# A change to a kernel

A Trainium2 kernel in raw Bass. Each change is traced through the code before it is run; then its result is given, and at the end why.

## The inputs

The reference program's inputs, by name, type and shape:

~~~text
x: float32 [4096, 64]
adj: int32 [4096, 4096]
L0_gnn_W: float32 [64, 64]
L0_gnn_a: float32 [128, 1]
L1_gnn_weight_w: float32 [64, 64]
L1_gnn_weight_a: float32 [128, 1]
L1_gnn_bias: float32 [64]
L2_gnn_W: float32 [64, 64]
L2_gnn_a: float32 [128, 1]
L3_gnn_W: float32 [64, 64]
L3_gnn_a: float32 [128, 1]
~~~

## The kernel

This version passes the check below. Parts that the changes do not touch are left out, as marked.

~~~python
from contextlib import ExitStack
import numpy as np
import concourse.bass as bass
from concourse import mybir
ALU = mybir.AluOpType
ACT = mybir.ActivationFunctionType
AX = mybir.AxisListType.X
F32 = mybir.dt.float32
F16 = mybir.dt.float16
BF16 = mybir.dt.bfloat16
I32 = mybir.dt.int32
P = 128
N = 4096
F = 64
TILES = N // P
LAYERS = 4
ALPHA = [0.2, 0.01, 0.2, 0.01]
# ... lines 18 to 22 left out
BITS = 16
WORDS = N // BITS
WORDS_C = P // BITS
TCOL = F
# ... lines 27 to 33 stand in the diff
MAXR = max(ROOM)
TILE_OF_CHUNK = [k for k in range(TILES) for _ in range(CHUNKS[k])]
# ... lines 36 to 46 stand in the diff
SEG = 4
SEGS = []
for _k in range(TILES):
    for _c in range(0, CHUNKS[_k], SEG):
        SEGS.append((_k, _c, min(SEG, CHUNKS[_k] - _c)))
NSEG = len(SEGS)
SEG0 = [min(q for q in range(NSEG) if SEGS[q][0] == k) for k in range(TILES)]
SEGN = [sum(1 for s in SEGS if s[0] == k) for k in range(TILES)]
# ... lines 55 to 63 stand in the diff
    return k if 0 <= k < TILES else None
def segs(k):
    return () if k is None else range(SEG0[k], SEG0[k] + SEGN[k])
# ... lines 67 to 79 stand in the diff
        def bank(name):
            return ctx.enter_context(nc.psum_tensor(name, [P, 512], F32))
# ... lines 82 to 118 stand in the diff
        nbr = sb("nbr", [P, MAXB], F32)
        nbrh = sb("nbrh", [P, 2, MAXB + BMAX], F16)
        deg = sb("deg", [P, TILES], F32)
        degb = sb("degb", [P, BMAX], BF16)
# ... lines 123 to 127 left out
        penalty = sb("penalty", [P, NCH * P], BF16)
        rank = sb("rank", [P, 2, MAXBC], F32)
        pick = sb("pick", [P, 2, 512], F32)
        picked = sb("picked", [P, 2, MAXBC], F32)
        index = sb("index", [P, NCH], I32)
# ... lines 133 to 139 stand in the diff
            "p (r n) -> p r n", r=RING)
        slots_t = arena[:, 2, :].bitcast(F32).rearrange("p (r n) -> p r n", r=TRING)
        dense_t = sb("dense_t", [P, SEG * P], F32)
        seg_max = sb("seg_max", [P, NSEG], F32)
        seg_sum = sb("seg_sum", [P, NSEG], F32)
# ... lines 145 to 150 left out
        lone_rows = arena[:, 3, 0:TILES * F].bitcast(F32).rearrange("p (k f) -> p k f", k=TILES)
        stats = sb("stats", [P, GROUP, 6], F32)
        mean_var = sb("mean_var", [P, 2, GROUP, 2], F32)
        stat = sb("stat", [P, 2, GROUP], F32)
# ... lines 155 to 169 stand in the diff
        wa_done = sem("wa_done")
        wx_copied = sem("wx_copied")
        dve = sem("dve")
# ... lines 173 to 182 left out
        word_made = sem("word_made")
        word_turned = sem("word_turned")
# ... lines 185 to 196 left out
        xt_copied = sem("xt_copied")
        wh_made = sem("wh_made")
        wh_copied = sem("wh_copied")
# ... lines 200 to 203 left out
        score_made = sem("score_made")
        slope_made = sem("slope_made")
        sloped = sem("sloped")
        masked = sem("masked")
        max_made = sem("max_made")
        exped = sem("exped")
        turned = sem("turned")
        turned_copied = sem("turned_copied")
# ... lines 212 to 220 left out
        stored = sem("stored")
# ... lines 222 to 234 left out
        d_elow = sem("d_elow")
        d_var = sem("d_var")
        d_ln = sem("d_ln")
# ... lines 238 to 256 stand in the diff
                for l in range(LAYERS):
                    for g in range(GROUPS):
                        if l < LAYERS - 1:
                            n = (l + 1) * GROUPS + g
                            sp.wait_ge(wh_copied, n + 1)
                            sp.dma_start(tab_v[l + 1][:, g * GROUP:(g + 1) * GROUP, :],
# ... lines 263 to 269 stand in the diff
            with sp.Else():
                for l in range(LAYERS):
                    with sp.Fori(0, TILES) as k:
# ... lines 273 to 279 stand in the diff
        def _(pool):
            def slot_rows(b):
                k0, n = BATCHES[b]
# ... lines 283 to 285 left out
                for k in range(k0, k0 + n):
                    at, w = (BASE[k] - BASE[k0]) * P, CHUNKS[k] * P
                    pool.wait_ge(signed, k + 1)
                    nc.gpsimd.tensor_tensor(inrow[:, at:at + w], begun[:, at:at + w], ended[:, at:at + w],
                                            ALU.subtract).then_inc(slots_made, 1)
            def columns(b):
                k0, n = BATCHES[b]
# ... lines 293 to 304 stand in the diff
                    pool.indirect_dma_start(
                        out=xg[:, c, :], out_offset=None, in_=table[l][:, :],
                        in_offset=bass.IndirectOffsetOnAxis(ap=index[:, c:c + 1], axis=0),
# ... lines 308 to 313 left out
            pool.wait_ge(loaded, 16 * NLOAD)
# ... lines 315 to 329 left out
            with pool.If(over_flag == 0):
                for l in range(1, LAYERS):
                    pool.wait_ge(written, 16 * (1 + l * GROUPS))
                    for k in range(TILES):
                        if k % GROUP == 0:
                            pool.wait_ge(aggregated, (l - 1) * NSEG + GROUP_END[k // GROUP])
                        gather(l, k)
            with pool.Else():
                for k in range(TILES):
                    pool.wait_ge(gathered[k], 16 * CHUNKS[k])
        @block.tensor
# ... lines 341 to 363 stand in the diff
                if l >= 1:
# ... lines 365 to 371 stand in the diff
                pe.wait_ge(mask_made, k + 1)
                if k >= CODE_BANKS:
                    pe.wait_ge(codes_read, k - CODE_BANKS + 1)
                codes = codes_ps[k % CODE_BANKS]
                w = WORDS_C + 1
                nc.tensor.matmul(codes[:, 0:TILES * w], ones_b[0:3, :], fix[:, :], start=True, stop=False)
# ... lines 378 to 385 left out
            def lists(b):
# ... lines 387 to 390 left out
                for j, (c0, nb) in enumerate(pieces(b)):
# ... lines 392 to 394 left out
                    for c in range(c0, c0 + nb):
                        k = TILE_OF_CHUNK[BASE[k0] + c]
                        t = nc.tensor.matmul(list_ps[q % 2][:, (c - c0) * w:(c - c0 + 1) * w],
                                             inrow[:, c * P:(c + 1) * P],
                                             nbrh[:, b % 2, (k - k0) * w:(k - k0 + 1) * w], start=True, stop=True)
                    t.then_inc(list_made, 1)
            for b in range(len(BATCHES) + 1):
                if b < len(BATCHES):
# ... lines 403 to 408 stand in the diff
                    first_slots(b)
                if b >= 1:
                    lists(b - 1)
            pe.wait_ge(over_made, 1)
            nc.tensor.matmul(off_ps[:, 0:1], ones[:, :], over_sum[:, :], start=True, stop=True).then_inc(over_summed, 1)
            pe.wait_ge(flag_made, 1)
            over_flag = pe.value_load(flag[0:1, 0:1], min_val=0, max_val=1)
            with pe.If(over_flag == 0):
                def spread(l, q):
# ... lines 418 to 431 stand in the diff
                    k, c0, m = SEGS[q]
                    n = l * NSEG + q
                    pe.wait_ge(exped, n + 1)
                    if n >= 2:
                        pe.wait_ge(turned_copied, n - 1)
                    for c in range(m):
                        t = nc.tensor.transpose(turned_ps[n % 2][:, c * P:(c + 1) * P],
                                                score[:, n % RING, c * P:(c + 1) * P], ident[:, :])
                    t.then_inc(turned, 1)
                def aggregate(l, q):
                    k, c0, m = SEGS[q]
                    n = l * NSEG + q
                    ng = l * GROUPS + k // GROUP
                    if k % GROUP == 0 and c0 == 0 and ng >= 2:
                        pe.wait_ge(agg_read, ng - 1)
                    pe.wait_ge(turned_copied, n + 1)
# ... lines 448 to 453 left out
                for l in range(LAYERS):
                    sum_rows(l)
                    for i in range(ROUNDS):
# ... lines 457 to 460 left out
                        if g is not None and l < LAYERS - 1:
                            pe.wait_ge(x_made, l * GROUPS + g + 1)
# ... lines 463 to 465 left out
                        k = tile_of("aggregate", i)
                        for q in segs(k):
                            aggregate(l, q)
                        k = tile_of("turn", i)
                        for q in segs(k):
                            turn(l, q)
                        k = tile_of("spread", i)
                        for q in segs(k):
                            spread(l, q)
            with pe.Else():
                for l in range(LAYERS):
# ... lines 477 to 481 left out
                    pe.wait_ge(wh_copied, (l + 1) * GROUPS)
                    for k in range(TILES):
# ... lines 484 to 486 left out
                        nc.tensor.transpose(banks[2 + n % 2][:, 0:P], tcol_wide(wh[:, k, TCOL:TCOL + 1]),
                                            ident[:, :]).then_inc(d_trow, 1)
# ... lines 489 to 504 left out
        def _(sc):
            def copy_wh(n, g):
                sc.wait_ge(wh_made, n + 1)
                nc.scalar.copy(wh[:, g * GROUP:(g + 1) * GROUP, :],
                               wh_ps[:, 0:GROUP * WX].rearrange("p (j f) -> p j f", j=GROUP)).then_inc(wh_copied, 1)
            def copy_xt(n):
                sc.wait_ge(xt_made, n + 1)
                if n >= 2:
                    sc.wait_ge(wh_made, n - 1)
                nc.scalar.copy(xt[:, n % 2, :], xt_ps[0:F, :]).then_inc(xt_copied, 1)
            def estimate_rstd(h, n, asked, logged, answered, count):
                sc.wait_ge(asked, count)
                nc.scalar.activation(rstd[:, h, 0:n], var[:, h, 0:n], ACT.Ln).then_inc(logged, 1)
                sc.wait_ge(logged, count)
# ... lines 519 to 535 stand in the diff
                nc.scalar.copy(wt[:, :], xt_ps[0:F, 0:F]).then_inc(wt_copied, 1)
            def make_mask(k):
                sc.wait_ge(adj_loaded[k % 3], 16 * (k // 3 + 1))
                if k >= 2:
                    sc.wait_ge(codes_made, k - 1)
                nc.scalar.activation(masks[:, k % 2, :], arena[:, k % 3, :], ACT.Sign, bias=half[:, :]).then_inc(mask_made, 1)
# ... lines 542 to 547 stand in the diff
                    at = (BASE[k] - BASE[k0]) * P
                    w = CHUNKS[k] * P
                    nc.scalar.activation(begun[:, at:at + w], slot_row[:, 0:w], ACT.Sign, bias=from_start[:, k:k + 1])
                    nc.scalar.activation(ended[:, at:at + w], slot_row[:, 0:w], ACT.Sign,
                                         bias=from_end[:, k:k + 1]).then_inc(signed, 1)
            for b in range(len(BATCHES) + 1):
                if b < len(BATCHES):
                    k0, n = BATCHES[b]
                    for k in range(k0, k0 + n):
# ... lines 557 to 559 left out
                        if k == GROUPS:
                            sc.wait_ge(wh_copied, GROUPS)
                            sc.dma_start(tab_v[0], wh[:, :, :]).then_inc(written, 16)
                if b >= 1:
                    slot_signs(b - 1)
            sc.wait_ge(flag_made, 1)
            over_flag = sc.value_load(flag[0:1, 0:1], min_val=0, max_val=1)
            with sc.If(over_flag == 0):
                def slope(l, q):
                    k, c0, m = SEGS[q]
                    n = l * NSEG + q
                    sc.wait_ge(score_made, n + 1)
                    if n >= RING:
# ... lines 573 to 579 stand in the diff
                    n = l * NSEG + q
                    sc.wait_ge(max_made, l * TILES + k + 1)
                    s = score[:, n % RING, 0:m * P]
                    nc.scalar.activation(s, s, ACT.Exp, bias=neg_max[:, k:k + 1],
                                         accum_out=seg_sum[:, q:q + 1]).then_inc(exped, 1)
                def copy_turned(l, q):
                    k, c0, m = SEGS[q]
                    n = l * NSEG + q
                    sc.wait_ge(turned, n + 1)
                    if n >= TRING:
                        sc.wait_ge(aggregated, n - TRING + 1)
                    nc.scalar.copy(slots_t[:, n % TRING, 0:m * P], turned_ps[n % 2][:, 0:m * P]).then_inc(turned_copied, 1)
                def elu_part(l, g):
                    sc.wait_ge(agg_read, l * GROUPS + g + 1)
                    nc.scalar.activation(elow[:, g % 2, :, :], num[:, g % 2, :, :], ACT.Exp).then_inc(elow_made, 1)
                for l in range(LAYERS):
                    for i in range(ROUNDS):
                        for q in segs(tile_of("copy_turned", i)):
                            copy_turned(l, q)
                        for q in segs(tile_of("slope", i)):
                            slope(l, q)
                        for q in segs(tile_of("exp", i)):
# ... lines 602 to 614 left out
            with sc.Else():
                e = 0
                for l in range(LAYERS):
# ... lines 618 to 620 left out
                    for k in range(TILES):
                        n = l * TILES + k
                        sc.wait_ge(d_trow, n + 1)
                        nc.scalar.copy(arena[:, 3, k * P:(k + 1) * P].bitcast(F32),
                                       banks[2 + n % 2][:, 0:P]).then_inc(d_trow_copied, 1)
                    z = arena[:, 2, :].bitcast(F32)
                    sc.wait_ge(d_trow_copied, (l + 1) * TILES)
                    sc.wait_ge(d_slope, l + 1)
                    with sc.Fori(0, TILES) as k:
                        sc.wait_ge(d_x, l * TILES + k + 1)
                        nc.scalar.activation(z, arena[:, 3, :].bitcast(F32), ACT.Identity,
                                             bias=sloped_own[:, bass.ds(k, 1)], scale=ALPHA[l]).then_inc(d_z, 1)
                        sc.wait_ge(d_max, l * TILES + k + 1)
                        nc.scalar.activation(z, arena[:, 1, :].bitcast(F32), ACT.Exp, bias=neg_max[:, 0:1],
                                             accum_out=seg_sum[:, 0:1]).then_inc(d_exp, 1)
                        for c4 in range(TILES // 4):
                            sc.wait_ge(d_turned, (l * TILES + k) * (TILES // 4) + c4 + 1)
                            nc.scalar.copy(dense_t[:, :], turned_ps[0][:, :]).then_inc(d_turned_copied, 1)
                        sc.wait_ge(d_low, l * TILES + k + 1)
# ... lines 640 to 642 left out
        def _(v):
# ... lines 644 to 646 left out
                ins.then_inc(dve, 1)
                v.wait_ge(dve, steps[0])
            def copy_wh(n, g):
# ... lines 650 to 655 stand in the diff
                t = nc.vector.tensor_copy(dst[:, :], src[:, :])
            t.then_inc(cast_made, 1)
            for l in range(LAYERS):
# ... lines 659 to 665 stand in the diff
                    if at[1] > 0:
                        v.wait_ge(*at)
            def done(ins, j=None, signal=None):
                signal = signal or dve
                if signal is dve:
                    steps[0] += 1
                    count = steps[0]
# ... lines 673 to 679 stand in the diff
                both = codes_ps[k % CODE_BANKS][:, 0:TILES * (WORDS_C + 1)].rearrange("p (c w) -> p c w", w=WORDS_C + 1)
                words = both[:, :, 0:WORDS_C]
                found = top[:, j * room:j * room + 8]
                done(nc.vector.max(out=found, in_=words), j)
                done(nc.vector.tensor_reduce(deg[:, k:k + 1], both[:, :, WORDS_C], AX, ALU.add), j,
# ... lines 685 to 689 left out
            def top_rounds(n, room, dst, buf, width, first=0):
                cur = 0
                for r in range(first, room // 8):
                    for j in range(n):
                        at = j * room + 8 * r
                        ready(j)
                        done(nc.vector.max(out=dst[:, at:at + 8], in_=buf(cur, j)), j)
                    if r < room // 8 - 1:
                        for j in range(n):
                            at = j * room + 8 * r
                            ready(j)
                            done(nc.vector.match_replace(out=buf(1 - cur, j), in_to_replace=dst[:, at:at + 8],
                                                         in_values=buf(cur, j), imm_value=0.0), j)
                        cur = 1 - cur
            def list_neighbours(b):
                k0, n = BATCHES[b]
                room = ROOM[k0]
                places = n * room
                ready()
                done(nc.vector.tensor_copy(degb[:, 0:n], deg[:, k0:k0 + n]), None, deg_made)
                top_rounds(n, room, top, lambda cur, j: key[:, cur, j, :], WORDS, first=1)
# ... lines 711 to 718 stand in the diff
                                             bit_mask[:, :].unsqueeze(1).broadcast_to(wide), ALU.bitwise_and))
                if b >= 1:
                    pick_neighbours(b - 1)
                v.wait_ge(off_made, b + 1)
                start, end = from_start[:, k0:k0 + n], from_end[:, k0:k0 + n]
                nc.vector.tensor_scalar(start, off_ps[:, 0:n], -1.0, 0.5, ALU.mult, ALU.add).then_inc(starts_made, 1)
                v.wait_ge(starts_made, b + 1)
                nc.vector.tensor_tensor(end, start, deg[:, k0:k0 + n], ALU.subtract).then_inc(ends_made, 1)
                lists_h = nbrh[:, b % 2, 0:n * (room + 1)].rearrange("p (t r) -> p t r", r=room + 1)
                nc.vector.tensor_scalar(lists_h[:, :, room], off_ps[:, 0:n], 0.5, 8.0 * CENTER, ALU.mult, ALU.min)
                ready()
                v.wait_ge(col_made, b + 1)
# ... lines 731 to 738 stand in the diff
            def pick_neighbours(b):
                k0, n = BATCHES[b]
                room = ROOM[k0]
                v.wait_ge(slots_made, k0 + n)
                nc.vector.tensor_scalar(penalty[:, BASE[k0] * P:BASE[k0 + n] * P],
                                        inrow[:, 0:(BASE[k0 + n] - BASE[k0]) * P], 2.0, -MASKED / 2,
                                        ALU.subtract, ALU.mult).then_inc(penalty_made, 1)
                for i, (c0, nb) in enumerate(pieces(b)):
                    q = PIECE0[b] + i
                    h = q % 2
                    c1 = BASE[k0] + c0
                    v.wait_ge(list_made, q + 1)
                    lists = list_ps[h][:, 0:nb * (room + 1)].rearrange("p (c r) -> p c r", r=room + 1)
                    shape = [P, nb, room]
# ... lines 753 to 757 left out
                    nc.vector.tensor_tensor(pk, pk, lists[:, :, 0:room], ALU.mult).then_inc(list_read, 1)
                    v.wait_ge(list_read, q + 1)
                    link(nc.vector.tensor_reduce(picked[:, h, 0:nb], pk, AX, ALU.add))
                    t = nc.vector.tensor_scalar(index[:, c1:c1 + nb], picked[:, h, 0:nb], float(CENTER), None, ALU.add)
                t.then_inc(index_made, 1)
            for b, (k0, n) in enumerate(BATCHES):
                for k in range(k0, k0 + n):
# ... lines 765 to 770 stand in the diff
            link(nc.vector.tensor_scalar(lonely[:, :], deg[:, :], 0.0, None, ALU.is_equal))
            link(nc.vector.tensor_tensor(over[:, 0, :], deg[:, :], limits[:, 0, :], ALU.is_gt))
            link(nc.vector.tensor_tensor(over[:, 1, :], from_end[:, :], limits[:, 1, :], ALU.is_lt))
            nc.vector.tensor_reduce(over_sum[:, :], over[:, :, :].rearrange("p a b -> p (a b)"), AX,
                                    ALU.add).then_inc(over_made, 1)
            v.wait_ge(over_summed, 1)
            nc.vector.tensor_scalar(flag[0:1, 0:1], off_ps[0:1, 0:1], 0.0, None, ALU.is_gt).then_inc(flag_made, 1)
            v.wait_ge(flag_made, 1)
            over_flag = v.value_load(flag[0:1, 0:1], min_val=0, max_val=1)
            def center(link, h, n, asked):
                wide = [P, n, F]
# ... lines 782 to 787 left out
                nc.vector.tensor_scalar(var[:, h, 0:n], st, 1.0 / F, EPS, ALU.mult, ALU.add).then_inc(asked, 1)
# ... lines 789 to 796 left out
            with v.If(over_flag == 0):
                def slope(l, g):
                    k = g * GROUP
                    nc.vector.tensor_scalar(sloped_own[:, k:k + GROUP], wh[:, k:k + GROUP, SCOL], ALPHA[l] - 1.0, None,
                                            ALU.mult).then_inc(slope_made, 1)
                def mask_scores(l, k):
                    for q in segs(k):
                        _, c0, m = SEGS[q]
# ... lines 805 to 811 stand in the diff
                    v.wait_ge(masked, l * NSEG + q + SEGN[k])
                    rm = seg_max[:, q:q + 1]
                    if SEGN[k] > 1:
                        rm = row_max[:, k:k + 1]
                        link(nc.vector.tensor_reduce(rm, seg_max[:, q:q + SEGN[k]], AX, ALU.max))
                    nc.vector.tensor_scalar(neg_max[:, k:k + 1], rm, FLOOR, -1.0, ALU.max, ALU.mult).then_inc(max_made, 1)
                def combine(l, g):
                    k0, h = g * GROUP, g % 2
                    y = num[:, h, :, :]
                    v.wait_ge(aggregated, l * NSEG + GROUP_END[g])
# ... lines 822 to 827 left out
                    src = den[:, :] if several else seg_sum[:, SEG0[k0]:SEG0[k0] + GROUP]
# ... lines 829 to 835 left out
                    v.wait_ge(agg_read, l * GROUPS + g + 1)
# ... lines 837 to 839 left out
                    if ELU[l]:
                        nc.vector.scalar_tensor_tensor(out=res[:, h, :, :], in0=y, scalar=0.0, in1=xs,
                                                       op0=ALU.max, op1=ALU.add).then_inc(res_made, 1)
                    else:
                        nc.vector.tensor_tensor(res[:, h, :, :], y, xs, ALU.add).then_inc(res_made, 1)
                def norm_stats(l, g):
                    h = g % 2
                    y = res[:, h, :, :]
                    v.wait_ge(res_made, l * GROUPS + g + 1)
                    if ELU[l]:
                        v.wait_ge(elow_made, sum(ELU[:l]) * GROUPS + g + 1)
# ... lines 851 to 858 left out
                    nc.vector.tensor_scalar(var[:, h, :], mean_var[:, h, :, 1], EPS, None, ALU.add).then_inc(var_made, 1)
                def norm_rows(l, g):
                    h = g % 2
                    st, r = stat[:, h, :], rstd[:, h, :]
                    v.wait_ge(rstd_made, l * GROUPS + g + 1)
# ... lines 864 to 871 left out
                for l in range(LAYERS):
                    for i in range(ROUNDS):
# ... lines 874 to 876 left out
                        if i == 0:
                            v.wait_ge(sum_made, l + 1)
                            nc.vector.tensor_scalar(sum_wh[:, :], wh_ps[:, 0:F], 1.0 / N, None,
                                                    ALU.mult).then_inc(sum_copied, 1)
                            v.wait_ge(sum_copied, l + 1)
# ... lines 882 to 890 stand in the diff
                            norm_rows(l, g)
                        g = group_of("center", i)
                        if g is not None:
                            norm_stats(l, g)
# ... lines 895 to 903 stand in the diff
                for l in range(LAYERS):
                    if l > 0:
                        for g in range(GROUPS):
                            copy_wh(l * GROUPS + g, g)
                    v.wait_ge(wh_copied, (l + 1) * GROUPS)
                    nc.vector.tensor_scalar(sloped_own[:, :], wh[:, :, SCOL], ALPHA[l], None, ALU.mult).then_inc(d_slope, 1)
                    own = wh[:, :, SCOL]
# ... lines 911 to 913 left out
                    with v.Fori(0, TILES) as k:
# ... lines 915 to 946 left out
                        center(dlink, 0, 1, d_var)
                        scale_rows(dlink, 0, 1, xs, d_rstd, l * TILES + k + 1, last)
                        while n[0] < per:
                            dlink(nc.vector.tensor_copy(stat[:, 0, 0:1], den[:, 0:1]))
# ... lines 951 to 978 stand in the diff
    import numpy as _np
    import concourse.bacc as _bacc
    from concourse import mybir as _mybir
# ... lines 982 to 992 stand in the diff
    for name, a in feeds.items():
# ... lines 994 to 1001 stand in the diff
~~~

## The check

Each version is built for the chip and then run in the instruction-level simulator with its race detector on. The run must end, and the outputs must be finite and agree with the reference within bounds. A version can fail by a data race, a semaphore race, a deadlock, NaN or inf, wrong values, a read of memory that it has not written, or a refusal by the build. The simulator fills memory that was never written with NaN and refuses most reads of bytes that still belong to an earlier tile.

## Change 1, to the kernel above

~~~diff
--- before.py
+++ after.py
@@ -27,7 +27,7 @@
 SCOL = F + 1
 WX = F + 2
 CHUNKS = [13, 6, 5, 4, 4] + [3] * 8 + [2] * 19
-ROOM = [96] + [24] * 3 + [16] * 16 + [8] * 12
+ROOM = [96] + [16] * 19 + [8] * 12
 BASE = [sum(CHUNKS[:k]) for k in range(TILES + 1)]
 NCH = BASE[TILES]
 MAXC = max(CHUNKS)
@@ -36,11 +36,14 @@
 CENTER = N // 2
 BATCHES = [(0, 1), (1, 3)] + [(k, 4) for k in range(4, TILES, 4)]
 BMAX = 4
+PART = 16
+PART_ROOM = 24
+LANES = max(ROOM) // PART
 for _k, _n in BATCHES:
     assert len(set(ROOM[_k:_k + _n])) == 1
 MAXB = max(n * ROOM[k] for k, n in BATCHES)
 MAXBC = max(sum(CHUNKS[k:k + n]) for k, n in BATCHES)
-CODE_BANKS = 3
+CODE_BANKS = 4
 GATHER_START = 4
 GROUP = 4
 GROUPS = TILES // GROUP
@@ -55,9 +58,9 @@
 GROUP_END = [SEG0[g * GROUP + GROUP - 1] + SEGN[g * GROUP + GROUP - 1] for g in range(GROUPS)]
 RING = 12
 TRING = 8
-LAG = {"spread": 0, "slope": 1, "mask": 1, "exp": 2, "turn": 3, "copy_turned": 4, "aggregate": 5,
-       "combine": 6, "elu": 7, "center": 8, "rstd": 9, "scale": 11, "turn_x": 12, "copy_x": 13,
-       "project": 14, "copy_wh": 15}
+LAG = {"spread": 0, "slope": 1, "mask": 1, "exp": 3, "turn": 4, "copy_turned": 5, "aggregate": 6,
+       "combine": 7, "elu": 8, "center": 9, "rstd": 10, "scale": 12, "turn_x": 13, "copy_x": 14,
+       "project": 15, "copy_wh": 16, "own": 18}
 ROUNDS = TILES + max(LAG.values())
 def tile_of(stage, i):
     k = i - LAG[stage]
@@ -67,13 +70,14 @@
 def group_of(stage, i):
     k = i - LAG[stage]
     return k // GROUP if 0 <= k < TILES and k % GROUP == GROUP - 1 else None
+CONST_WIDTHS = [P, P, P, WORDS_C + 1, NCH, MAXR, BITS, 2 * TILES]
 def pieces(b):
     k0, n = BATCHES[b]
     per = 512 // (ROOM[k0] + 1)
     total = BASE[k0 + n] - BASE[k0]
     return [(c, min(per, total - c)) for c in range(0, total, per)]
 PIECE0 = [sum(len(pieces(j)) for j in range(b)) for b in range(len(BATCHES) + 1)]
-def gat_kernel(nc, x_in, adj, adj_t, weights, avecs, bias, consts, out):
+def gat_kernel(nc, x_in, adj, adj_t, weights, bias, consts, out):
     with ExitStack() as ctx:
         def sb(name, shape, dt):
             return ctx.enter_context(nc.sbuf_tensor(name, shape, dt))
@@ -82,37 +86,35 @@
         def sem(name):
             return ctx.enter_context(nc.semaphore(name))
         table = [nc.dram_tensor(f"table{l}", [N, WX], F32, kind="Internal").ap() for l in range(LAYERS)]
-        ident = sb("ident", [P, P], F32)
-        ones = sb("ones", [P, P], F32)
+        packed = sb("packed", [P, sum(CONST_WIDTHS)], F32)
+        ident, ones, before_f, packer_f, slot_col, room_row, bit_next, limits_row = [
+            packed[:, sum(CONST_WIDTHS[:i]):sum(CONST_WIDTHS[:i + 1])] for i in range(len(CONST_WIDTHS))]
+        limits = limits_row.rearrange("p (a k) -> p a k", a=2)
         before = sb("before", [P, P], BF16)
         packer = sb("packer", [P, WORDS_C + 1], BF16)
         half = sb("half", [P, 1], F32)
         ones_b = sb("ones_b", [P, P], BF16)
+        found = sb("found", [P, 2, LANES * PART_ROOM], F32)
         fix_f = sb("fix_f", [3, TILES * (WORDS_C + 1)], F32)
         fix = sb("fix", [3, TILES * (WORDS_C + 1)], BF16)
         ident_b = sb("ident_b", [P, P], BF16)
-        before_f = sb("before_f", [P, P], F32)
-        packer_f = sb("packer_f", [P, WORDS_C + 1], F32)
         slot_row = sb("slot_row", [P, MAXC * P], F32)
-        slot_col = sb("slot_col", [P, NCH], F32)
-        room_row = sb("room_row", [P, MAXR], F32)
         bit_mask = sb("bit_mask", [P, BITS], I32)
-        bit_next = sb("bit_next", [P, BITS], F32)
         wx = sb("wx", [F, LAYERS, WX], F32)
         wt = sb("wt", [F, F], F32)
-        av = sb("av", [F, LAYERS, 2], F32)
         bias_sb = sb("bias_sb", [P, F], F32)
         x = sb("x", [P, TILES, F], F32)
         wh = sb("wh", [P, TILES, WX], F32)
         xt = sb("xt", [F, 2, GROUP * P], F32)
+        part = sb("part", [P, GROUPS, F], F32)
         sum_wh = sb("sum_wh", [P, F], F32)
         arena = sb("arena", [P, 4, N], I32)
         masks = arena[:, 3, :].bitcast(BF16).rearrange("p (b n) -> p b n", b=2)
         key = sb("key", [P, 2, BMAX, WORDS], F32)
         top = sb("top", [P, MAXB], F32)
         topi = sb("topi", [P, MAXB], I32)
-        word16 = sb("word16", [P, MAXB], I32)
-        word16_f = sb("word16_f", [P, MAXB], F32)
+        word = sb("word", [P, MAXB], I32)
+        word_f = sb("word_f", [P, MAXB], F32)
         bitv = sb("bitv", [P, MAXB * BITS], I32)
         colv = sb("colv", [P, MAXB * BITS], F32)
         cand = sb("cand", [P, 2, MAXB * BITS], F32)
@@ -133,7 +135,6 @@
         lonely = sb("lonely", [P, TILES], F32)
         over = sb("over", [P, 2, TILES], F32)
         over_sum = sb("over_sum", [P, 1], F32)
-        limits = sb("limits", [P, 2, TILES], F32)
         flag = sb("flag", [1, 1], I32)
         xg = sb("xg", [P, NCH, WX], F32)
         score = arena[:, 0:2, :].bitcast(F32).rearrange("p a n -> p (a n)")[:, 0:RING * SEG * P].rearrange(
@@ -155,15 +156,17 @@
         var = sb("var", [P, 2, GROUP], F32)
         rstd = sb("rstd", [P, 2, GROUP], F32)
         banks = [bank(f"bank{i}") for i in range(8)]
-        codes_ps = [banks[0], banks[1], banks[5]]
+        codes_ps = [banks[0], banks[1], banks[5], banks[6]]
         turned_ps = banks[0:2]
-        score_ps = banks[2:4]
+        score_ps = [banks[2], banks[3], banks[6]]
         off_ps = banks[2]
         list_ps = [banks[3], banks[4]]
         agg_ps = banks[4:6]
-        xt_ps = banks[6]
-        wh_ps = banks[7]
+        xt_ps = wh_ps = banks[7]
         loaded = sem("loaded")
+        x_loaded = sem("x_loaded")
+        slots_loaded = sem("slots_loaded")
+        partial_made = sem("partial_made")
         adj_loaded = [sem(f"adj_loaded{i}") for i in range(3)]
         wt_done = sem("wt_done")
         wt_copied = sem("wt_copied")
@@ -238,19 +241,26 @@
         d_rstd = sem("d_rstd")
         d_x = sem("d_x")
         d_dve = sem("d_dve")
-        NLOAD = 13 + 2 * LAYERS
+        NLOAD = 4
         block = ctx.enter_context(nc.Block())
-        x_v = x_in.rearrange("(k p) f -> p k f", p=P)
-        out_v = out.rearrange("(k p) f -> p k f", p=P)
-        tab_v = [t.rearrange("(k p) f -> p k f", p=P) for t in table]
+        tab_v = [t.rearrange("(p k) f -> p k f", p=P) for t in table]
         def tcol_wide(ap):
             return ap.broadcast_to([P, P])
         @block.sync
         def _(sp):
+            sp.dma_start(wx[:, :, :], weights).then_inc(loaded, 16)
+            sp.dma_start(packed[:, :], consts["packed"]).then_inc(loaded, 16)
+            sp.dma_start(fix_f[:, :], consts["fix"]).then_inc(loaded, 16)
+            sp.dma_start(bit_mask[:, :], consts["bit_mask"]).then_inc(loaded, 16)
             for k in range(TILES):
                 if k >= 3:
                     sp.wait_ge(mask_made, k - 2)
                 sp.dma_start(arena[:, k % 3, :], adj_t[k]).then_inc(adj_loaded[k % 3], 16)
+                if k == 0:
+                    sp.dma_start(x[:, :, :], x_in).then_inc(x_loaded, 16)
+                    sp.dma_start(slot_row[:, :], consts["slot_row"]).then_inc(slots_loaded, 16)
+                    sp.dma_start(bias_sb[:, :], bias.rearrange("(o f) -> o f", o=1).broadcast_to([P, F])).then_inc(
+                        slots_loaded, 16)
             sp.wait_ge(flag_made, 1)
             over_flag = sp.value_load(flag[0:1, 0:1], min_val=0, max_val=1)
             with sp.If(over_flag == 0):
@@ -263,7 +273,7 @@
                                          wh[:, g * GROUP:(g + 1) * GROUP, :]).then_inc(written, 16)
                         else:
                             sp.wait_ge(x_made, l * GROUPS + g + 1)
-                            sp.dma_start(out_v[:, g * GROUP:(g + 1) * GROUP, :],
+                            sp.dma_start(out[:, g * GROUP:(g + 1) * GROUP, :],
                                          x[:, g * GROUP:(g + 1) * GROUP, :]).then_inc(stored, 16)
                 sp.wait_ge(stored, 16 * GROUPS)
                 sp.wait_ge(written, 16 * (1 + (LAYERS - 1) * GROUPS))
@@ -273,7 +283,7 @@
                         sp.wait_ge(d_x, l * TILES + k + 1)
                         sp.dma_start(arena[:, 0, :], adj[bass.ts(k, P), :]).then_inc(d_adj, 16)
                 sp.wait_ge(d_x, LAYERS * TILES + 1)
-                sp.dma_start(out_v, x[:, :, :]).then_inc(stored, 16)
+                sp.dma_start(out, x[:, :, :]).then_inc(stored, 16)
                 sp.wait_ge(stored, 16)
                 sp.wait_ge(written, 16)
         @block.gpsimd
@@ -293,12 +303,12 @@
                 places = n * ROOM[k0]
                 wide = [P, places, BITS]
                 pool.wait_ge(word_made, b + 1)
-                nc.gpsimd.tensor_copy(word16_f[:, 0:places], word16[:, 0:places]).then_inc(word_turned, 1)
+                nc.gpsimd.tensor_copy(word_f[:, 0:places], word[:, 0:places]).then_inc(word_turned, 1)
                 pool.wait_ge(word_turned, b + 1)
                 if b >= 1:
                     pool.wait_ge(col_used, b)
                 nc.gpsimd.tensor_tensor(colv[:, 0:places * BITS].rearrange("p (r b) -> p r b", b=BITS),
-                                        word16_f[:, 0:places].unsqueeze(2).broadcast_to(wide),
+                                        word_f[:, 0:places].unsqueeze(2).broadcast_to(wide),
                                         bit_next[:, :].unsqueeze(1).broadcast_to(wide), ALU.add).then_inc(col_made, 1)
             def gather(l, k):
                 for c in range(BASE[k], BASE[k + 1]):
@@ -341,23 +351,21 @@
         def _(pe):
             def turn_rows(n, g):
                 if n >= 1:
-                    pe.wait_ge(xt_copied, n)
+                    pe.wait_ge(wh_copied, n)
                 for j in range(GROUP):
                     t = nc.tensor.transpose(xt_ps[0:F, j * P:(j + 1) * P], x[:, g * GROUP + j, :], ident[:, :])
                 t.then_inc(xt_made, 1)
             def project_rows(n, l):
                 pe.wait_ge(xt_copied, n + 1)
-                if n >= 1:
-                    pe.wait_ge(wh_copied, n)
                 for j in range(GROUP):
                     t = nc.tensor.matmul(wh_ps[:, j * WX:(j + 1) * WX], xt[:, n % 2, j * P:(j + 1) * P],
                                          wx[:, l, :], start=True, stop=True)
                 t.then_inc(wh_made, 1)
             def sum_rows(l):
-                pe.wait_ge(wh_copied, (l + 1) * GROUPS)
-                for k in range(TILES):
-                    t = nc.tensor.matmul(wh_ps[:, 0:F], ones[:, :], wh[:, k, 0:F],
-                                         start=(k == 0), stop=(k == TILES - 1))
+                pe.wait_ge(partial_made, (l + 1) * GROUPS)
+                for g in range(GROUPS):
+                    t = nc.tensor.matmul(wh_ps[:, 0:F], ones[:, :], part[:, g, :],
+                                         start=(g == 0), stop=(g == GROUPS - 1))
                 t.then_inc(sum_made, 1)
             pe.wait_ge(loaded, 16 * NLOAD)
             for l in range(LAYERS):
@@ -365,7 +373,7 @@
                     pe.wait_ge(wx_copied, l)
                 nc.tensor.transpose(xt_ps[0:F, 0:F], wx[:, l, 0:F], ident[0:F, 0:F]).then_inc(wt_done, 1)
                 pe.wait_ge(wt_copied, l + 1)
-                nc.tensor.matmul(wh_ps[0:F, 0:2], wt[:, :], av[:, l, :], start=True, stop=True).then_inc(wa_done, 1)
+                nc.tensor.matmul(wh_ps[0:F, 0:2], wt[:, :], wx[:, l, F:WX], start=True, stop=True).then_inc(wa_done, 1)
             pe.wait_ge(wx_copied, LAYERS)
             pe.wait_ge(cast_made, 1)
             def pack(k):
@@ -403,6 +411,8 @@
                     k0, n = BATCHES[b]
                     for k in range(k0, k0 + n):
                         pack(k)
+                        if k == 0:
+                            pe.wait_ge(x_loaded, 16)
                         if k < GROUPS:
                             turn_rows(k, k)
                             project_rows(k, 0)
@@ -418,14 +428,15 @@
                     k, c0, m = SEGS[q]
                     n = l * NSEG + q
                     pe.wait_ge(gathered[k], 16 * CHUNKS[k] * (l + 1))
-                    if n >= 2:
-                        pe.wait_ge(masked, n - 1)
-                    at = (BASE[k] + c0) * P
-                    nc.tensor.matmul(score_ps[n % 2][:, 0:m * P], ident_b[:, :], penalty[:, at:at + m * P],
+                    bank = score_ps[n % len(score_ps)]
+                    if n >= len(score_ps):
+                        pe.wait_ge(masked, n - len(score_ps) + 1)
+                    c1 = BASE[k] + c0
+                    nc.tensor.matmul(bank[:, 0:m * P], ident_b[:, :], penalty[:, c1 * P:(c1 + m) * P],
                                      start=True, stop=False)
                     for c in range(m):
-                        t = nc.tensor.matmul(score_ps[n % 2][:, c * P:(c + 1) * P],
-                                             tcol_wide(xg[:, BASE[k] + c0 + c, TCOL:TCOL + 1]), ident[:, :],
+                        t = nc.tensor.matmul(bank[:, c * P:(c + 1) * P],
+                                             tcol_wide(xg[:, c1 + c, TCOL:TCOL + 1]), ident[:, :],
                                              start=False, stop=(c == m - 1))
                     t.then_inc(score_made, 1)
                 def turn(l, q):
@@ -519,17 +530,6 @@
                 nc.scalar.activation(rstd[:, h, 0:n], rstd[:, h, 0:n], ACT.Exp, scale=-0.5).then_inc(answered, 1)
             nc.scalar.preload_act_table_set("natural_log_exp_and_others")
             for l in range(LAYERS):
-                sc.dma_start(wx[:, l, 0:F], weights[l]).then_inc(loaded, 16)
-                sc.dma_start(av[:, l, :], avecs[l]).then_inc(loaded, 16)
-            for dst, src in [(ident, "ident"), (packer_f, "packer"), (fix_f, "fix"), (ones, "ones"),
-                             (before_f, "before"), (bit_mask, "bit_mask"), (bit_next, "bit_next"),
-                             (slot_row, "slot_row"), (slot_col, "slot_col"), (room_row, "room_row"),
-                             (limits, "limits")]:
-                d = dst[:, :] if len(dst.shape) == 2 else dst[:, :, :].rearrange("p a b -> p (a b)")
-                sc.dma_start(d, consts[src]).then_inc(loaded, 16)
-            sc.dma_start(bias_sb[:, :], bias.rearrange("(o f) -> o f", o=1).broadcast_to([P, F])).then_inc(loaded, 16)
-            sc.dma_start(x[:, :, :], x_v).then_inc(loaded, 16)
-            for l in range(LAYERS):
                 sc.wait_ge(wt_done, l + 1)
                 if l >= 1:
                     sc.wait_ge(wa_done, l)
@@ -542,6 +542,8 @@
             def slot_signs(b):
                 k0, n = BATCHES[b]
                 sc.wait_ge(ends_made, b + 1)
+                if b == 0:
+                    sc.wait_ge(slots_loaded, 32)
                 if b >= 1:
                     sc.wait_ge(slots_made, k0)
                 for k in range(k0, k0 + n):
@@ -573,7 +575,7 @@
                         sc.wait_ge(turned, n - RING + 1)
                     if k % GROUP == 0 and c0 == 0:
                         sc.wait_ge(slope_made, l * GROUPS + k // GROUP + 1)
-                    nc.scalar.activation(score[:, n % RING, 0:m * P], score_ps[n % 2][:, 0:m * P], ACT.Relu,
+                    nc.scalar.activation(score[:, n % RING, 0:m * P], score_ps[n % len(score_ps)][:, 0:m * P], ACT.Relu,
                                          bias=sloped_own[:, k:k + 1], scale=ALPHA[l] - 1.0).then_inc(sloped, 1)
                 def exponentials(l, q):
                     k, c0, m = SEGS[q]
@@ -650,6 +652,10 @@
                 v.wait_ge(wh_made, n + 1)
                 nc.vector.tensor_copy(wh[:, g * GROUP:(g + 1) * GROUP, :],
                                       wh_ps[:, 0:GROUP * WX].rearrange("p (j f) -> p j f", j=GROUP)).then_inc(wh_copied, 1)
+            def sum_group(n, g):
+                v.wait_ge(wh_copied, n + 1)
+                nc.vector.tensor_reduce(part[:, g, :], wh[:, g * GROUP:(g + 1) * GROUP, 0:F].rearrange("p j f -> p f j"),
+                                        AX, ALU.add).then_inc(partial_made, 1)
             nc.vector.memset(half[:, :], -0.5)
             v.wait_ge(loaded, 16 * NLOAD)
             for dst, src in [(packer, packer_f), (fix, fix_f), (ones_b, ones), (before, before_f), (ident_b, ident)]:
@@ -659,7 +665,7 @@
                 v.wait_ge(wa_done, l + 1)
                 nc.vector.tensor_copy(wx[:, l, TCOL:TCOL + 1], wh_ps[0:F, 1:2])
                 nc.vector.tensor_copy(wx[:, l, SCOL:SCOL + 1], wh_ps[0:F, 0:1]).then_inc(wx_copied, 1)
-            lane = [(dve, 0)] * BMAX
+            lane = [(dve, 0)] * max(BMAX, LANES)
             counts = {}
             def ready(j=None):
                 for at in set(lane if j is None else [lane[j]]):
@@ -673,7 +679,7 @@
                 else:
                     count = counts[signal] = counts.get(signal, 0) + 1
                 ins.then_inc(signal, 1)
-                for t in range(BMAX) if j is None else [j]:
+                for t in range(len(lane)) if j is None else [j]:
                     lane[t] = (signal, count)
             def first_round(k, j, room):
                 v.wait_ge(codes_made, k + 1)
@@ -711,8 +717,8 @@
                 ready()
                 done(nc.vector.tensor_copy(topi[:, 0:places], top[:, 0:places]))
                 ready()
-                done(nc.vector.tensor_scalar(word16[:, 0:places], topi[:, 0:places], WORDS - 1, 4,
-                                             ALU.bitwise_and, ALU.logical_shift_left), None, word_made)
+                done(nc.vector.tensor_scalar(word[:, 0:places], topi[:, 0:places], WORDS - 1, None,
+                                             ALU.bitwise_and), None, word_made)
                 wide = [P, places, BITS]
                 done(nc.vector.tensor_tensor(bitv[:, 0:places * BITS].rearrange("p (r b) -> p r b", b=BITS),
                                              topi[:, 0:places].unsqueeze(2).broadcast_to(wide),
@@ -731,8 +737,19 @@
                 done(nc.vector.scalar_tensor_tensor(out=cand[:, 0, 0:places * BITS], in0=bitv[:, 0:places * BITS],
                                                     scalar=0.0, in1=colv[:, 0:places * BITS], op0=ALU.is_gt,
                                                     op1=ALU.mult), None, col_used)
-                w = room * BITS
-                top_rounds(n, room, nbr, lambda cur, j: cand[:, cur, j * w:(j + 1) * w], w)
+                if room > PART:
+                    w = PART * BITS
+                    parts = room // PART
+                    top_rounds(parts, PART_ROOM, found[:, 0, :], lambda cur, j: cand[:, cur, j * w:(j + 1) * w], w)
+                    ready()
+                    top_rounds(1, room, nbr, lambda cur, j: found[:, cur, 0:parts * PART_ROOM], parts * PART_ROOM)
+                    ready()
+                    done(nc.vector.tensor_scalar(found[:, 0, 0:room], nbr[:, 0:room], 0.0, None, ALU.is_gt))
+                    ready()
+                    done(nc.vector.tensor_reduce(limits[:, 0, k0:k0 + 1], found[:, 0, 0:room], AX, ALU.add))
+                else:
+                    w = room * BITS
+                    top_rounds(n, room, nbr, lambda cur, j: cand[:, cur, j * w:(j + 1) * w], w)
                 ready()
                 done(nc.vector.tensor_scalar(lists_h[:, :, 0:room], nbr[:, 0:places].rearrange("p (t r) -> p t r", r=room),
                                              float(-1 - CENTER), 0.5, ALU.add, ALU.mult), None, nbr_made)
@@ -765,6 +782,7 @@
                     first_round(k, k - k0, ROOM[k0])
                     if k < GROUPS:
                         copy_wh(k, k)
+                        sum_group(k, k)
                 list_neighbours(b)
             pick_neighbours(len(BATCHES) - 1)
             ready()
@@ -805,7 +823,7 @@
                         n = l * NSEG + q
                         y = score[:, n % RING, 0:m * P]
                         v.wait_ge(sloped, n + 1)
-                        nc.vector.tensor_tensor_reduce(out=y, in0=score_ps[n % 2][:, 0:m * P], in1=y, scale=1.0,
+                        nc.vector.tensor_tensor_reduce(out=y, in0=score_ps[n % len(score_ps)][:, 0:m * P], in1=y, scale=1.0,
                                                        scalar=MASKED, op0=ALU.add, op1=ALU.max,
                                                        accum_out=seg_max[:, q:q + 1]).then_inc(masked, 1)
                     q = SEG0[k]
@@ -882,9 +900,12 @@
                             link(nc.vector.tensor_tensor(lone_rows[:, :, :],
                                                          sum_wh[:, :].unsqueeze(1).broadcast_to([P, TILES, F]),
                                                          lonely[:, :].unsqueeze(2).broadcast_to([P, TILES, F]), ALU.mult))
-                        g = group_of("copy_wh", i)
+                        k = tile_of("mask", i)
+                        if k is not None:
+                            mask_scores(l, k)
+                        g = group_of("own", i)
                         if g is not None and l < LAYERS - 1:
-                            v.wait_ge(wh_copied, (l + 1) * GROUPS + g + 1)
+                            sum_group((l + 1) * GROUPS + g, g)
                             slope(l + 1, g)
                         g = group_of("scale", i)
                         if g is not None:
@@ -895,9 +916,6 @@
                         g = group_of("combine", i)
                         if g is not None:
                             combine(l, g)
-                        k = tile_of("mask", i)
-                        if k is not None:
-                            mask_scores(l, k)
             with v.Else():
                 nc.vector.memset(stat[:, 0, 0:1], 0.0).then_inc(d_x, 1)
                 v.wait_ge(d_x, 1)
@@ -951,28 +969,23 @@
 def _constants():
     p = np.arange(P)
     packer = np.zeros((P, WORDS_C + 1), np.float32)
-    packer[p, p // BITS] = WORDS * 2.0 ** (p % BITS) / 2
+    packer[p, p % WORDS_C] = WORDS * 2.0 ** (p // WORDS_C) / 2
     packer[:, WORDS_C] = 0.5
     fix = np.zeros((3, TILES, WORDS_C + 1), np.float32)
     fix[0, :, 0:WORDS_C] = WORDS * 2.0 ** BITS / 2
     fix[1, :, 0:WORDS_C] = -WORDS / 2
-    fix[2, :, 0:WORDS_C] = np.arange(WORDS).reshape(TILES, WORDS_C)
+    fix[2, :, 0:WORDS_C] = np.arange(WORDS).reshape(WORDS_C, TILES).T
     fix[0, :, WORDS_C] = P / 2
     slot = np.concatenate([np.arange(c) for c in CHUNKS]) * P
     def rows(a):
-        return np.ascontiguousarray(np.broadcast_to(a, (P, len(a))))
+        return np.broadcast_to(np.asarray(a), (P, len(a)))
+    packed = [np.eye(P), np.ones((P, P)), p[:, None] < p[None, :], packer, slot[None, :] + p[:, None],
+              rows(np.arange(MAXR)), rows(WORDS * np.arange(BITS) + 1), rows(ROOM + [-P * c for c in CHUNKS])]
     return {
-        "ident": np.eye(P, dtype=np.float32),
-        "ones": np.ones((P, P), np.float32),
-        "before": (p[:, None] < p[None, :]).astype(np.float32),
-        "packer": packer,
+        "packed": np.concatenate([a.astype(np.float32) for a in packed], axis=1),
         "fix": fix.reshape(3, -1),
-        "slot_row": rows(np.arange(MAXC * P, dtype=np.float32)),
-        "slot_col": (slot[None, :] + p[:, None]).astype(np.float32),
-        "room_row": rows(np.arange(MAXR, dtype=np.float32)),
-        "bit_mask": rows((WORDS << np.arange(BITS)).astype(np.int32)),
-        "bit_next": rows(np.arange(1, BITS + 1, dtype=np.float32)),
-        "limits": rows(np.array(ROOM + [-P * c for c in CHUNKS], np.float32)),
+        "slot_row": rows(np.arange(MAXC * P)).astype(np.float32),
+        "bit_mask": rows(WORDS << np.arange(BITS)).astype(np.int32),
     }
 def kernel(x, adj, L0_gnn_W, L0_gnn_a, L1_gnn_weight_w, L1_gnn_weight_a, L1_gnn_bias,
            L2_gnn_W, L2_gnn_a, L3_gnn_W, L3_gnn_a):
@@ -982,11 +995,11 @@
     from concourse.bass_utils import run_bass_kernel_spmd as _run
     adj = _np.asarray(adj)
     adj_t = adj.reshape(TILES, P, TILES, P).transpose(0, 3, 2, 1).reshape(TILES, P, N)
-    feeds = {"x": x, "adj": adj, "adj_t": adj_t, "bias": L1_gnn_bias,
-             "w0": L0_gnn_W, "w1": L1_gnn_weight_w, "w2": L2_gnn_W, "w3": L3_gnn_W,
-             "a0": L0_gnn_a, "a1": L1_gnn_weight_a, "a2": L2_gnn_a, "a3": L3_gnn_a}
-    for i in range(LAYERS):
-        feeds[f"a{i}"] = _np.asarray(feeds[f"a{i}"]).reshape(2, F).T
+    layers = [(L0_gnn_W, L0_gnn_a), (L1_gnn_weight_w, L1_gnn_weight_a), (L2_gnn_W, L2_gnn_a), (L3_gnn_W, L3_gnn_a)]
+    weights = _np.stack([_np.concatenate([_np.asarray(w), _np.asarray(a).reshape(2, F).T], axis=1) for w, a in layers],
+                        axis=1)
+    feeds = {"x": _np.asarray(x).reshape(TILES, P, F).transpose(1, 0, 2), "adj": adj, "adj_t": adj_t,
+             "weights": weights, "bias": L1_gnn_bias}
     feeds.update({f"c_{n}": a for n, a in _constants().items()})
     nc = _bacc.Bacc("TRN2", target_bir_lowering=False, num_devices=1)
     arrays, aps = {}, {}
@@ -994,8 +1007,8 @@
         a = _np.ascontiguousarray(a)
         arrays[f"in_{name}"] = a
         aps[name] = nc.dram_tensor(f"in_{name}", a.shape, _mybir.dt.from_np(a.dtype), kind="ExternalInput").ap()
-    out = nc.dram_tensor("out_x", (N, F), _mybir.dt.float32, kind="ExternalOutput").ap()
-    gat_kernel(nc, aps["x"], aps["adj"], aps["adj_t"], [aps[f"w{i}"] for i in range(4)],
-               [aps[f"a{i}"] for i in range(4)], aps["bias"],
+    out = nc.dram_tensor("out_x", (P, TILES, F), _mybir.dt.float32, kind="ExternalOutput").ap()
+    gat_kernel(nc, aps["x"], aps["adj"], aps["adj_t"], aps["weights"], aps["bias"],
                {n[2:]: a for n, a in aps.items() if n.startswith("c_")}, out)
-    return _run(nc, [arrays], core_ids=[0]).results[0]["out_x"]
+    out_x = _run(nc, [arrays], core_ids=[0]).results[0]["out_x"]
+    return _np.asarray(out_x).reshape(P, TILES, F).transpose(1, 0, 2).reshape(N, F)
~~~

### Trace

1. Hunks in order.
   - ROOM tiles 1-3 go from 24 to 16.
   - PART, PART_ROOM and LANES are added; CODE_BANKS becomes 4.
   - LAG is stretched, with "own" at 18.
   - CONST_WIDTHS and one `packed` tensor replace eight constants; `found` and `part` are added; `word16` becomes `word`; `av` goes.
   - `codes_ps` gains bank 6, `score_ps` gains bank 6, and `xt_ps` and `wh_ps` share bank 7.
   - Semaphores `x_loaded`, `slots_loaded` and `partial_made` are new; NLOAD is 4.
   - Table rows are laid out as (p k). Loads move to sync.
   - `sum_rows` uses `part`. `spread` rotates three banks.
   - Tile 0's list is made in two levels and writes `limits`.
   - `mask_scores` moves earlier in a round.
   - Packer, fix, bit_next and the host layouts change.

2. Table row against index. Node tile c, partition p is stored at row p*32+c. The packer puts p in word w=p%8, bit b=p//8, so p=8b+w and the row is 256b+32w+c. `np.arange(WORDS).reshape(WORDS_C, TILES).T` gives [c,w]=32w+c, and `bit_next` is 256b+1, so word+bit_next is row+1. Check c=3, p=77: w=5, b=9, 2304+160+3=2467=77*32+3. The maximum is 255+3840+1=4096. `topi & 255` recovers the word. The key arithmetic with signs ±1 still gives 256*bits+word, below 2^24. (4096-1-2048)/2=1023.5 is exact in fp16. The numbers agree.

3. Host layouts. x goes in as [P,TILES,F], and `out` is reversed by transpose(1,0,2). Weights stack to [F,LAYERS,66] with columns F and F+1 holding the two vectors. Does the copy into `wx[:, l, TCOL]` overwrite an operand still being read? `v.wait_ge(wa_done, l + 1)` closes that. Column 1 goes to TCOL and column 0 to SCOL, in the same roles as with `av`.

4. Constants. Widths 128,128,128,9,94,96,16,64 match the host list eye, ones, before, packer, slot, room, bit, limits in order. `ident[:, :]` slices an AP, which is legal.

5. Removed loads. `loaded` reaches 64 with wx, packed, fix and bit_mask, the full total. `slot_row` is read by scalar after `slots_loaded` 32, again both full counts. Is `bias_sb` read by vector without a wait? Scalar waits 32, then `signed`, pool's `slots_made`, and vector's `v.wait_ge(slots_made, k0 + n)`; the chain orders it. x is first read by `turn_rows(0,0)` after `x_loaded`; pack(0) comes before and needs only adjacency tile 0, which sync issues earlier, so no cycle.

6. Two-level list. LANES=6 and `lane` has 6 entries. Candidates are 96*16=1536=6*256. `found` is 2 x 144. First level: r=0..2 writes found[:,0,j*24+8r]. Second level: 12 rounds alternate found[:,0] and found[:,1]; the last max reads index 1, then `ready()` precedes the is_gt write to found[:,0]. Could a part with more than 24 neighbours lose some silently? `limits[:, 0, 0]` becomes the count found, so `deg > limits` sets the over flag and takes the dense branch. Nonzero values are distinct, so match_replace is sound. The local `found` in `first_round` is a separate function local. The limits write lands before `over` reads it, with `ready()` between.

7. Pieces with room 16: 512//17=30, batch 1 needs 15 chunks, 255 columns. The ROOM values agree inside each batch.

8. Bank 7 shared. Setup: transpose, wt_copied, matmul, wx_copied, next transpose; serial. n=1: `turn_rows` waits wh_copied 1; `project_rows` waits xt_copied 2 before overwriting the transposed rows. Layer l: could the first turn overwrite `sum_rows` output before it is read? PE waits `x_made`, which vector raises after its wait on `sum_copied`. Closed.

9. Bank 6. Codes k=3,7,..,31 wait codes_read k-3. Score seg n=2 writes it after `flag_made`, which follows all code reads. For scores, n=3 waits masked 1, n=20 waits masked 18: segment n-3 is masked, and masking itself waits sloped, so both readers are finished.

10. `part`. `tensor_reduce` reads [P,64,4] with j innermost and writes 64. It waits wh_copied n+1. PE waits 8(l+1). Does layer l+1's write overtake `sum_rows(l)`? Vector waited `sum_made` at i==0. The next overwrite of wh follows a later project, which PE issues after `sum_rows` has waited on these reductions. Group 7 of "own" is round 49, and ROUNDS is 50, so all 8 increments occur. The dense branch's PE lines are only partly printed; whether they call `sum_rows` cannot be read.

11. Pipeline cycles. Segments per tile are 4,2,2,1,...; NSEG=37.
    - Spread n=3 in PE round 0 waits masked 1, supplied by scalar and vector round 1, which need score_made 1.
    - Turn of tile 0 in PE round 4, seg 2, waits turned_copied 1, in scalar round 5; scalar round 4 needs spread of tile 3 and max of tile 1, both earlier.
    - Slope n=12 waits turned 1, from PE round 4; the slope of tile 7 is in round 8.
    - Copy n=8 in scalar round 8 waits aggregated 1, PE round 6.
    - Aggregate tile 8 in PE round 14 waits agg_read 1, from vector round 10.
    - Turn_x of group g is round 4g+16 after scale in 4g+15; project 4g+18, copy 4g+19, next turn 4g+20.

    Masking first in vector round i waits on scalar round i, which needs PE round at most i-1 and vector round i-1. No cycle appears.

12. Half-buffers. `res[h]` is read by scale at 4g+15 and rewritten by combine g+2 at 4g+18. elow for g+2 waits agg_read g+2, later than `norm_stats(g)`.

13. Space. Growth is 1152 (`found`) + 2048 (`part`) - 32 = 3168 bytes per partition. Printed tensors: arena 65536, xg 24816, penalty 24064, cand 12288, wh 8448, x 8192, key 8192, slot_row 6656, bitv and colv 12288, and smaller ones reach about 192 KB before the change. The left-out declarations (`inrow`, `begun`, `ended`, `num`, `elow`, `res`) could add some 11520+6144, giving near 209-210 KB against about 212,800 bytes. The total cannot be formed, since dtypes and aliases there are unprinted. This is the main open risk, but no printed line exceeds the limit.

14. Weighing. The index permutation, bank sharing and ring waits all close on printed lines. The riskiest new access is bank 7 shared by transposes and projections, closed by `pe.wait_ge(wh_copied, n)` and `pe.wait_ge(xt_copied, n + 1)`. What remains is the SBUF total and the unseen dense branch. The forecast is that it passes.

Verdict before the run: it passes the check (chance of passing: 80 in 100).

### Result

The version passed the check.

## Why change 1 passed

A near version failed with a data race:

~~~text
PsumBankConflict: PSUM bank conflict (core 0): Activation READ(bank2) and the earlier PE WRITE(bank2) both use PSUM bank 2, partitions 0-31, and nothing orders them: the earlier instruction is PE instruction #1414 and engine Activation is only synchronized with PE instructions through #1405.
Prior Instruction I-3252 :  PE Matmult out=[dt.float32@bank2_set+384:[[512, 128], [1, 128]]] in=[dt.float32@packed_set:[[663, 128], [1, 128]], dt.float32@xg_set+3958:[[6204, 128], [0, 128]]] start_tensor_calc=False stop_tensor_calc=True tile_size=(128, 128) tile_position=(0, 0)  update:S[score_made]++1
[cut]
~~~

From that version to this one (the hunks that bear on the fault; 5 others are left out):

~~~diff
--- before.py
+++ after.py
@@ -63,17 +63,4 @@
        "project": 15, "copy_wh": 16, "own": 18}
 ROUNDS = TILES + max(LAG.values())
-def half_banks():
-    places, holder, cursor = [], [0] * 4, 0
-    for n in range(LAYERS * NSEG):
-        wide = SEGS[n % NSEG][2] > 2
-        if wide and cursor % 2:
-            cursor = (cursor + 1) % 4
-        halves = [cursor, cursor + 1] if wide else [cursor]
-        places.append((cursor // 2, cursor % 2 * 256, max(holder[h] for h in halves)))
-        for h in halves:
-            holder[h] = n + 1
-        cursor = (cursor + len(halves)) % 4
-    return places
-HALVES = half_banks()
 def tile_of(stage, i):
     k = i - LAG[stage]
@@ -170,12 +157,11 @@
         rstd = sb("rstd", [P, 2, GROUP], F32)
         banks = [bank(f"bank{i}") for i in range(8)]
-        codes_ps = [banks[0], banks[1], banks[5]]
+        codes_ps = [banks[0], banks[1], banks[5], banks[6]]
         turned_ps = banks[0:2]
-        score_ps = banks[2:4]
+        score_ps = [banks[2], banks[3], banks[6]]
         off_ps = banks[2]
         list_ps = [banks[3], banks[4]]
         agg_ps = banks[4:6]
-        xt_ps = banks[6]
-        wh_ps = banks[7]
+        xt_ps = wh_ps = banks[7]
         loaded = sem("loaded")
         x_loaded = sem("x_loaded")
@@ -445,12 +429,12 @@
                     n = l * NSEG + q
                     pe.wait_ge(gathered[k], 16 * CHUNKS[k] * (l + 1))
-                    b, at, free = HALVES[n]
-                    if free:
-                        pe.wait_ge(masked, free)
+                    bank = score_ps[n % len(score_ps)]
+                    if n >= len(score_ps):
+                        pe.wait_ge(masked, n - len(score_ps) + 1)
                     c1 = BASE[k] + c0
-                    nc.tensor.matmul(score_ps[b][:, at:at + m * P], ident_b[:, :], penalty[:, c1 * P:(c1 + m) * P],
+                    nc.tensor.matmul(bank[:, 0:m * P], ident_b[:, :], penalty[:, c1 * P:(c1 + m) * P],
                                      start=True, stop=False)
                     for c in range(m):
-                        t = nc.tensor.matmul(score_ps[b][:, at + c * P:at + (c + 1) * P],
+                        t = nc.tensor.matmul(bank[:, c * P:(c + 1) * P],
                                              tcol_wide(xg[:, c1 + c, TCOL:TCOL + 1]), ident[:, :],
                                              start=False, stop=(c == m - 1))
@@ -593,6 +576,5 @@
                     if k % GROUP == 0 and c0 == 0:
                         sc.wait_ge(slope_made, l * GROUPS + k // GROUP + 1)
-                    b, at, _ = HALVES[n]
-                    nc.scalar.activation(score[:, n % RING, 0:m * P], score_ps[b][:, at:at + m * P], ACT.Relu,
+                    nc.scalar.activation(score[:, n % RING, 0:m * P], score_ps[n % len(score_ps)][:, 0:m * P], ACT.Relu,
                                          bias=sloped_own[:, k:k + 1], scale=ALPHA[l] - 1.0).then_inc(sloped, 1)
                 def exponentials(l, q):
@@ -842,7 +823,6 @@
                         n = l * NSEG + q
                         y = score[:, n % RING, 0:m * P]
-                        b, at, _ = HALVES[n]
                         v.wait_ge(sloped, n + 1)
-                        nc.vector.tensor_tensor_reduce(out=y, in0=score_ps[b][:, at:at + m * P], in1=y, scale=1.0,
+                        nc.vector.tensor_tensor_reduce(out=y, in0=score_ps[n % len(score_ps)][:, 0:m * P], in1=y, scale=1.0,
                                                        scalar=MASKED, op0=ALU.add, op1=ALU.max,
                                                        accum_out=seg_max[:, q:q + 1]).then_inc(masked, 1)
~~~

The easiest place to break is score PSUM reuse. Segment n takes `score_ps[n % len(score_ps)]`, a whole bank, and `spread` waits `masked` at n-2, so segments up to n-3, the last holder, are masked. Each masking waits `v.wait_ge(sloped, n + 1)`, so the ScalarE read and the VectorE read are both over before TensorE writes again. Between those points no other segment touches the bank.

The near version packed narrow segments into halves through `half_banks`. Its wait, `pe.wait_ge(masked, free)`, covered only earlier holders of the halves being written, so TensorE could fill one half while ScalarE read the other. The message fits: a write at `bank2_set+384`, the second 128 columns of the upper half, carrying `S[score_made]++1`, against an Activation read of bank 2 ordered only through #1405, not #1414. The reader is likely `slope` on the other half; its instruction is cut from the message.

The deciding rule is in the PSUM page and in the message: two engines are kept apart by bank and 32-partition quadrant, not by address. On trn2 the near version could raise `PSUM_COLLISION` and read wrong data (not run).

The trace in hindsight. The forecast was right. Step 9 decided it: n=20 waits masked 18, so segment 17 is masked, after its slope. Step 9 is false in one detail: "codes k=3,7,..,31 wait codes_read k-3". With CODE_BANKS 4 the wait starts at k=4, so k=3 does not wait; as the first user of bank 6 it needs none. Steps 8 and 11 recount correctly. Step 4's widths sum to 663, the row step in the near message. Step 12 names `agg_read` g+2 for group g+2; counted as in step 11, that wait is for g+3 in layer 0, and its conclusion stands. Step 13's growth of 3168 bytes is right, but its 209-210 KB leaves that growth out: its own figures, 192 KB before the change plus 17664 and 3168 bytes, come to nearly 213 KB. Its totals also rested on left-out lines, and the pass settles that the tensors fit. Step 10's doubt about the dense branch rests on left-out lines.

To carry over. When a change alters how PSUM score segments share banks, check that each TensorE write waits for every other engine's reads anywhere in that bank and quadrant, not just in the columns written.
